# A change to a kernel

A Trainium2 kernel in Tile for eight cores. Each change is traced through the code before it is run; then its result is given, and at the end why.

## The inputs

From the reference program:

~~~python
kernel_name = 'mk_adj_preln_d1_adj_r2_b8da49'
_drawn_inputs = setup_float32
def setup_float32(seed: int=0):
    np.random.seed(seed)
    _w = jnp.asarray
    def _rec_inputs():
        import jax
        import jax.numpy as jnp
        _gk = jax.random.key(0)
        x = 7.22e-05 + 1 * jax.random.normal(jax.random.fold_in(_gk, 1), (32, 256, 1024), jnp.float32)
        _w = (1.0 + jnp.arange(256, dtype=jnp.float32)) ** (-0.5)
        _w = _w / _w.mean()
        _pij = jnp.clip(0.0078125 * _w[:, None] * _w[None, :], 0.0, 1.0)
        _a = jax.random.uniform(jax.random.fold_in(_gk, 2), (256, 256)) < _pij
        _a = jnp.logical_or(_a, jnp.swapaxes(_a, -1, -2))
        _a = jnp.logical_or(_a, jnp.eye(256, dtype=bool))
        _af = _a.astype(jnp.float32)
        _af = _af * jax.random.uniform(jax.random.fold_in(_gk, 3), (256, 256), jnp.float32, 0.05, 0.0885215)
        adj = _af
        return (x, adj)
    x, adj = _rec_inputs()
    def _L0_gnn_setup():
        import jax, jax.numpy as jnp
        import numpy as np
        B, S, N = (8, 256, 1024)
        HID = 256
        K = 8
        def _construct_adj(x, k):
            Bn, Sn, Nn = x.shape
            fv = x.mean(axis=1)
            nf = fv / jnp.linalg.norm(fv, axis=1, keepdims=True)
            sim = nf[:, :, None] * nf[:, None, :]
            kk = min(k, Nn - 1)
            _, idx = jax.lax.top_k(sim, kk + 1)
            idx = idx[..., 1:]
            b_ix = jnp.arange(Bn)[:, None, None]
            r_ix = jnp.arange(Nn)[None, :, None]
            adj = jnp.zeros((Bn, Nn, Nn), x.dtype).at[b_ix, r_ix, idx].set(1.0)
            adj = jnp.maximum(adj, jnp.swapaxes(adj, 1, 2))
            d = jnp.arange(Nn)
            adj = adj.at[:, d, d].set(1.0)
            return adj
        def _gc(x, adj, W, b):
            deg = adj.sum(axis=2, keepdims=True)
            deg = jnp.where(deg == 0, jnp.ones_like(deg), deg)
            h = x @ W.T + b
            return jnp.einsum('bij,bjh->bih', adj / deg, h)
        key = jax.random.key(0)
        k0, k1, k2 = jax.random.split(key, 3)
        x = jax.random.normal(k0, (B, S, N), jnp.float32)
        W1 = jax.random.normal(k1, (HID, S), jnp.float32) * 0.02
        b1 = jnp.zeros((HID,), jnp.float32)
        W2 = jax.random.normal(k2, (S, HID), jnp.float32) * 0.02
        b2 = jnp.zeros((S,), jnp.float32)
        return {'x': x, 'W1': W1, 'b1': b1, 'W2': W2, 'b2': b2}
    _L0_gnn_all = _L0_gnn_setup()
    _L0_gnn_in = {k: v for k, v in _L0_gnn_all.items() if k in ('b1', 'b2')}
    del _L0_gnn_all
    return {'x': x, 'adj': adj, 'L0_gnn_b1': _L0_gnn_in['b1'], 'L0_gnn_b2': _L0_gnn_in['b2']}
def setup_float32(seed=0):
    import zlib
    import numpy as np
    out = dict(_drawn_inputs(seed))
    spreads = {'L0_gnn_b1': (0.0, 0.555), 'L0_gnn_b2': (0.0, 0.1)}
    factors = {}
    for name, (base, spread) in spreads.items():
        noise = np.random.default_rng([zlib.crc32(name.encode()), seed]).standard_normal(out[name].shape)
        drawn = base * np.exp(spread * noise) if base else spread * noise
        out[name] = jnp.asarray(drawn.astype(out[name].dtype))
    for name, factor in factors.items():
        out[name] = (out[name] * factor).astype(out[name].dtype)
    return out
def setup_inputs():
    return {k: jnp.asarray(v).astype(jnp.bfloat16) for k, v in setup_float32(0).items()}
~~~

## The kernel

This version passes the check below.

~~~python
from concourse import mybir
from concourse.masks import make_identity
from concourse.replica_groups import (
    CoreAddress,
    get_dma_mask_from_physical,
    logical_to_physical_core_id,
)
ACT = mybir.ActivationFunctionType
OP = mybir.AluOpType
BF = mybir.dt.bfloat16
F32 = mybir.dt.float32
NB = 4
EPS = 1e-5
BIG = 1.0e30
LOWEST = -3.0e38
N_WARM = 12
def input_shard_spec():
    return {"x": (("core_a", "core_b", "hbm"), None, None)}
def kernel(tc, ins, outs):
    nc = tc.nc
    x, adj, b1, b2 = ins["x"], ins["adj"], ins["L0_gnn_b1"], ins["L0_gnn_b2"]
    out = outs[0]
    v, s, g, t = nc.vector, nc.scalar, nc.gpsimd, nc.tensor
    with (
        tc.sbuf_pool(name="const", bufs=1) as cp,
        tc.sbuf_pool(name="big", bufs=1) as bp,
        tc.sbuf_pool(name="work", bufs=2) as wp,
        tc.psum_pool(name="pp", bufs=4) as pp,
        tc.psum_pool(name="pq", bufs=2) as pq,
        tc.psum_pool(name="sm", bufs=1) as sm,
    ):
        xs = [bp.tile([128, 2, 1024], BF, name=f"x{b}") for b in range(NB)]
        os_ = [bp.tile([128, 2, 1024], BF, name=f"o{b}") for b in range(NB)]
        recv = [bp.tile([128, 7, 2, 1024], BF, name=f"rv{b}") for b in range(NB)]
        w = cp.tile([128, 2, 256], BF, name="w")
        bb = cp.tile([128, 2, 2], BF, name="bb")
        ident = cp.tile([128, 128], BF, name="ident")
        delta = cp.tile([8, 8], F32, name="delta")
        half = cp.tile([8, 128], F32, name="half")
        sel = cp.tile([8, 8, 128], BF, name="sel")
        eps = cp.tile([128, 1], F32, name="eps")
        tiny = cp.tile([128, 1], F32, name="tiny")
        zeros = cp.tile([128, 512], BF, name="zeros")
        bias = cp.tile([128, 2, 2], F32, name="bias")
        wt = cp.tile([128, 2, 256], BF, name="wt")
        ws = cp.tile([128, 2, 256], BF, name="ws")
        rz = [cp.tile([128, 2, 64], BF, name=f"rz{i}") for i in range(2)]
        mt2 = [cp.tile([128, 8, 2], BF, name=f"mt{i}") for i in range(2)]
        with (
            tc.manual_schedule(),
            tc.collective(
                replica_groups=[list(range(8))], shared_outs=[rv[:] for rv in recv], sems=7 * NB
            ) as cc,
        ):
            for st in range(2):
                nc.sync.dma_start(out=xs[0][:, st, 0:512], in_=x[0, st * 128 : (st + 1) * 128, 0:512])
                s.dma_start(out=xs[0][:, st, 512:1024], in_=x[0, st * 128 : (st + 1) * 128, 512:1024])
            nc.sync.dma_start(out=w[:], in_=adj.rearrange("(a p) n -> p a n", p=128))
            for b in range(1, NB):
                nc.sync.dma_start(out=xs[b][:], in_=x[b].rearrange("(a p) n -> p a n", p=128))
            v.memset(eps[:], EPS)
            s.activation(out=tiny[:], in_=eps[:], func=ACT.Sqrt)
            s.dma_start(out=bb[:, 0, :], in_=b1.rearrange("(a p) -> p a", p=128))
            s.dma_start(out=bb[:, 1, :], in_=b2.rearrange("(a p) -> p a", p=128))
            v.memset(zeros[:], 0.0)
            for i in range(2):
                v.memset(rz[i][:], 0.0)
                v.memset(mt2[i][:], 1.0)
            v.memset(half[:], 0.5)
            make_identity(nc, ident[:])
            g.tensor_copy(out=delta[:], in_=ident[0:8, 0:8])
            g.tensor_scalar(
                out=sel[:],
                in0=ident[0:8, 0:8].unsqueeze(2).to_broadcast([8, 8, 128]),
                scalar1=-BIG, scalar2=None, op0=OP.mult,
            )
            for _ in range(N_WARM):
                wm = pq.tile([128, 512], F32, name="wm", tag="pq")
                t.matmul(wm[:], zeros[:, 0:128], zeros[:], start=True, stop=True)
            wtp = sm.tile([128, 2, 256], BF, name="wtp", tag="misc")
            st6s, mvs = {}, {}
            def bn(b, st, h):
                if (b, 0) not in st6s:
                    st6s[b, 0] = wp.tile([128, 2, 2, 6], F32, name="st6")
                    mvs[b] = wp.tile([128, 2, 2], F32, name="mv")
                v.bn_stats(out=st6s[b, 0][:, st, h, :], in_=xs[b][:, st, h * 512 : (h + 1) * 512])
                st6s.setdefault(b, set()).add((st, h))
            def bn_missing(b, st):
                done = st6s.get(b, set())
                for h in range(2):
                    if (st, h) not in done:
                        bn(b, st, h)
            def compute(b):
                xb, ob = xs[b], os_[b]
                rzb, mt = rz[b % 2], mt2[b % 2]
                def fill(st, h):
                    if b + 1 < NB:
                        bn(b + 1, st, h)
                u = wp.tile([128, 2, 1024], BF, name="u")
                sd = wp.tile([128, 2], F32, name="sd")
                r = wp.tile([128, 2], F32, name="r")
                wr = wp.tile([128, 2, 256], BF, name="wr")
                bn_missing(b, 0)
                mv = mvs[b]
                def aggr(st):
                    v.bn_aggr(out=mv[:, st, :], in_=st6s[b, 0][:, st, :, :])
                    s.activation(
                        out=sd[:, st : st + 1], in_=mv[:, st, 1:2], func=ACT.Sqrt, bias=eps[:], scale=1.0
                    )
                def mk_u(st):
                    v.tensor_scalar(
                        out=u[:, st, :], in0=xb[:, st, :], scalar1=mv[:, st, 0:1], scalar2=mv[:, st, 0:1],
                        op0=OP.max, op1=OP.subtract,
                    )
                def mk_r(st):
                    with nc.allow_low_precision(reason="bf16 matmul operand"):
                        v.reciprocal(
                            out=rzb[:, st, 0:64:9], in_=sd[:, st : st + 1].to_broadcast([128, 8])
                        )
                    v.reciprocal(out=r[:, st : st + 1], in_=sd[:, st : st + 1])
                def mk_wr(st):
                    v.tensor_scalar(
                        out=wr[:, st, :], in0=wt[:, st, :], scalar1=r[:, st : st + 1], scalar2=1.0 / 9.0,
                        op0=OP.mult, op1=OP.mult,
                    )
                aggr(0)
                bn_missing(b, 1)
                if b == 0:
                    for a in range(2):
                        for c in range(2):
                            t.transpose(
                                wtp[:, c, a * 128 : (a + 1) * 128], w[:, a, c * 128 : (c + 1) * 128], ident[:]
                            )
                    s.activation(out=wt[:], in_=wtp[:], func=ACT.Copy)
                mk_u(0)
                aggr(1)
                mk_r(0)
                mk_u(1)
                mk_wr(0)
                mk_r(1)
                mk_wr(1)
                if b == 0:
                    s.activation(out=ws[:], in_=wtp[:], func=ACT.Copy, scale=1.0 / 9.0)
                f8 = sm.tile([8, 128], F32, name="f8", tag="f8")
                def mk_f8(st):
                    for q in range(8):
                        t.matmul(
                            f8[:], rzb[:, st, q * 8 : q * 8 + 8], u[:, st, q * 128 : (q + 1) * 128],
                            start=(st == 0 and q == 0), stop=(st == 1 and q == 7),
                        )
                p1 = {}
                def mk_p1(st):
                    for h in range(2):
                        for kt in range(2):
                            if st == 0:
                                p1[kt, h] = pp.tile([128, 512], F32, name="p1", tag="pp")
                            t.matmul(
                                p1[kt, h][:], wr[:, st, kt * 128 : (kt + 1) * 128],
                                u[:, st, h * 512 : (h + 1) * 512],
                                start=(st == 0), stop=False, skip_group_check=True,
                            )
                mk_f8(0)
                mk_p1(0)
                mk_f8(1)
                c16 = wp.tile([8, 16], F32, name="c16")
                f8b = wp.tile([8, 128], F32, name="f8b")
                v.max(out=c16[:, 0:8], in_=f8[:])
                v.match_replace(out=f8b[:], in_to_replace=c16[:, 0:8], in_values=f8[:], imm_value=LOWEST)
                v.max(out=c16[:, 8:16], in_=f8b[:])
                dd = wp.tile([8, 8, 10], F32, name="dd")
                v.tensor_tensor(
                    out=dd[:], in0=c16[:, 0:10].unsqueeze(1).to_broadcast([8, 8, 10]),
                    in1=delta[:].unsqueeze(2).to_broadcast([8, 8, 10]), op=OP.mult,
                )
                misc = sm.tile([128, 512], F32, name="misc", tag="misc")
                ft = misc[:, 0:8]
                rr = misc[:, 32:112]
                ss = misc[:, 128:132].rearrange("p (a b) -> p a b", a=2)
                e1p = misc[:, 144:146]
                qp = misc[0:8, 256:512]
                p1s = wp.tile([128, 8, 256], BF, name="p1s")
                for qq in range(4):
                    pt = pq.tile([128, 2, 256], F32, name="pt", tag="pq")
                    for i in range(2):
                        q = qq * 2 + i
                        for st in range(2):
                            t.matmul(
                                pt[:, i, :], u[:, st, q * 128 : (q + 1) * 128], wr[:, st, :],
                                start=(st == 0), stop=(st == 1),
                            )
                        for st in range(2):
                            t.matmul(
                                ft[:, q : q + 1], u[:, st, q * 128 : (q + 1) * 128], rzb[:, st, 0:1],
                                start=(st == 0), stop=(st == 1),
                            )
                    s.activation(out=p1s[:, qq * 2 : qq * 2 + 2, :], in_=pt[:], func=ACT.Copy)
                t.matmul(rr, half[:], dd[:].rearrange("p a b -> p (a b)"), start=True, stop=True)
                mk_p1(1)
                v16 = wp.tile([128, 16], F32, name="v16")
                rb = wp.tile([128, 80], F32, name="rb")
                v.max(out=v16[:, 0:8], in_=rr)
                v.match_replace(out=rb[:], in_to_replace=v16[:, 0:8], in_values=rr, imm_value=LOWEST)
                v.max(out=v16[:, 8:16], in_=rb[:])
                thr = wp.tile([128, 2], F32, name="thr")
                v.tensor_tensor(out=thr[:], in0=v16[:, 0:16:8], in1=v16[:, 1:16:8], op=OP.add)
                gt = wp.tile([128, 8], F32, name="gt")
                g8 = wp.tile([8, 128], F32, name="g8")
                m8 = wp.tile([8, 128], BF, name="m8")
                v.tensor_scalar(out=gt[:], in0=ft, scalar1=thr[:, 0:1], scalar2=None, op0=OP.is_lt)
                v.tensor_scalar(out=g8[:], in0=f8[:], scalar1=thr[0:8, 0:1], scalar2=None, op0=OP.is_lt)
                v.scalar_tensor_tensor(
                    out=mt[:, :, 0], in0=ft, scalar=thr[:, 1:2], in1=gt[:], op0=OP.is_gt, op1=OP.mult
                )
                v.scalar_tensor_tensor(
                    out=m8[:], in0=f8[:], scalar=thr[0:8, 1:2], in1=g8[:], op0=OP.is_gt, op1=OP.mult
                )
                mbd = wp.tile([8, 8, 128], BF, name="mbd")
                g.tensor_tensor(
                    out=mbd[:], in0=m8[:].unsqueeze(1).to_broadcast([8, 8, 128]),
                    in1=ident[0:8, 0:8].unsqueeze(2).to_broadcast([8, 8, 128]), op=OP.mult,
                )
                for kt in range(2):
                    for q in range(8):
                        t.matmul(
                            ss[:, kt, :], p1s[:, q, kt * 128 : (kt + 1) * 128], mt[:, q, :],
                            start=(q == 0), stop=(q == 7),
                        )
                for h in range(2):
                    for kt in range(2):
                        for q in range(4):
                            t.matmul(
                                p1[kt, h][:, q * 128 : (q + 1) * 128], sel[:, h * 4 + q, :], m8[:],
                                start=False, stop=(q == 3), skip_group_check=True,
                            )
                fill(0, 0)
                if b == 0:
                    v.tensor_copy(out=bias[:], in_=bb[:])
                d1 = wp.tile([128, 2], F32, name="d1")
                ht = wp.tile([128, 2], F32, name="ht")
                h8 = wp.tile([128, 2], BF, name="h8")
                wv = wp.tile([128, 2], F32, name="wv")
                e1 = wp.tile([128, 2], F32, name="e1")
                v.tensor_tensor(out=d1[:], in0=ss[:, :, 0], in1=bias[:, 0, :], op=OP.add)
                v.scalar_tensor_tensor(
                    out=ht[:], in0=ss[:, :, 1], scalar=9.0 / 1024.0, in1=bias[:, 0, :],
                    op0=OP.mult, op1=OP.add,
                )
                h1 = wp.tile([128, 2, 1024], BF, name="h1")
                sums = wp.tile([128, 2, 2], F32, name="sums")
                def relu(h):
                    s.activation(
                        out=h1[:, 0, h * 512 : (h + 1) * 512], in_=p1[0, h][:], func=ACT.Relu,
                        bias=d1[:, 0:1], accum_out=sums[:, 0, h : h + 1],
                    )
                    v.scalar_tensor_tensor(
                        out=h1[:, 1, h * 512 : (h + 1) * 512], in0=p1[1, h][:], scalar=d1[:, 1:2],
                        in1=zeros[:], op0=OP.add, op1=OP.max, accum_out=sums[:, 1, h : h + 1],
                    )
                relu(0)
                v.tensor_scalar(out=h8[:], in0=ht[:], scalar1=0.0, scalar2=8.0, op0=OP.max, op1=OP.mult)
                for so in range(2):
                    for kt in range(2):
                        t.matmul(
                            e1p[:, so : so + 1], ws[:, kt, so * 128 : (so + 1) * 128], h8[:, kt : kt + 1],
                            start=(kt == 0), stop=(kt == 1),
                        )
                relu(1)
                v.tensor_scalar(
                    out=wv[:], in0=h8[:], scalar1=9.0 / 1024.0 - 1.0, scalar2=None, op0=OP.mult
                )
                ts_ = wp.tile([128, 2], F32, name="ts")
                v.tensor_tensor(out=ts_[:], in0=sums[:, :, 0], in1=sums[:, :, 1], op=OP.add)
                v2 = wp.tile([128, 2, 8], BF, name="v2")
                v.scalar_tensor_tensor(
                    out=v2[:], in0=ts_[:].unsqueeze(2).to_broadcast([128, 2, 8]), scalar=9.0 / 1024.0,
                    in1=wv[:].unsqueeze(2).to_broadcast([128, 2, 8]), op0=OP.mult, op1=OP.add,
                )
                v.tensor_tensor(out=e1[:], in0=e1p, in1=bias[:, 1, :], op=OP.add)
                p2 = {}
                def mk_p2(h):
                    hs = slice(h * 512, (h + 1) * 512)
                    for so in range(2):
                        pool, tag = (pq, "pq") if h == 0 else (pp, "pp")
                        p2[so, h] = pool.tile([128, 512], F32, name="p2", tag=tag)
                        for kt in range(2):
                            t.matmul(
                                p2[so, h][:], ws[:, kt, so * 128 : (so + 1) * 128], h1[:, kt, hs],
                                start=(kt == 0), stop=False,
                            )
                        if h == 0:
                            t.matmul(p2[so, h][:], ident[:], xb[:, so, hs], start=False, stop=False)
                mk_p2(0)
                mk_p2(1)
                for kt in range(2):
                    t.matmul(qp, v2[:, kt, :], ws[:, kt, :], start=(kt == 0), stop=(kt == 1))
                qs = wp.tile([8, 256], BF, name="qs")
                s.activation(out=qs[:], in_=qp, func=ACT.Copy)
                fill(0, 1)
                for so in range(2):
                    for h in range(2):
                        t.matmul(
                            p2[so, h][:], qs[:, so * 128 : (so + 1) * 128],
                            mbd[:, h * 4 : h * 4 + 4, :].rearrange("p a b -> p (a b)"),
                            start=False, stop=True,
                        )
                for so in range(2):
                    s.activation(
                        out=ob[:, so, 0:512], in_=p2[so, 0][:], func=ACT.Identity, bias=e1[:, so : so + 1]
                    )
                    v.scalar_tensor_tensor(
                        out=ob[:, so, 512:1024], in0=p2[so, 1][:], scalar=e1[:, so : so + 1],
                        in1=xb[:, so, 512:1024], op0=OP.add, op1=OP.add,
                    )
            def ship(b):
                for arm in tc.SwitchCoreId([mybir.EngineType.Pool, mybir.EngineType.SP], n=128):
                    me = arm.logical % 8
                    base = arm.logical - me
                    phys = [logical_to_physical_core_id(base + q, arm.node_id_4) for q in range(8)]
                    if me == 0:
                        if b == 0:
                            cc.wait_entry_barrier(synchronizes=[])
                        masks = [get_dma_mask_from_physical(phys[q], phys[0]) for q in range(8)]
                        for so in range(2):
                            nc.sync.dma_start(
                                out=out[b, so * 128 : (so + 1) * 128, :], in_=os_[b][:, so, :]
                            )
                        for q in range(1, 8):
                            cc.wait_inc(
                                cc.sems[b * 7 + q - 1], 2 * masks[q].bit_count(),
                                acquire=[recv[b][:, q - 1]],
                            )
                            nc.sync.dma_start(
                                out=out[q * NB + b].rearrange("(a p) n -> p a n", p=128),
                                in_=recv[b][:, q - 1],
                            )
                    else:
                        dst = CoreAddress.from_physical(phys[0])
                        mask = get_dma_mask_from_physical(phys[me], phys[0])
                        for so in range(2):
                            cc.remote_dma(
                                recv[b][:, me - 1, so, :], os_[b][:, so, :],
                                remote_sem=cc.sems[b * 7 + me - 1],
                                pid=dst.pnc, routing_id=dst.rid, dma_engine_mask=mask,
                            )
            for b in range(NB):
                compute(b)
                ship(b)
~~~

## The check

Each version is built for the chip and then run in the instruction-level simulator with its race detector on. The run must end, and the outputs must be finite and agree with the reference within bounds. A version can fail by a data race, a semaphore race, a deadlock, NaN or inf, wrong values, a read of memory that it has not written, or a refusal by the build. The simulator fills memory that was never written with NaN and refuses most reads of bytes that still belong to an earlier tile. Tile gives a tile its slot at its first write; tiles of one tag take their slots in the order in which the code first writes them, while other ready work may be reordered; a deadlock over slots is found when the kernel is built. The race detector takes semaphore waits and drains, with what follows from them, as order. Queue order serves between TensorE's matmuls and transposes, except in the row-tile case below; on another engine it does not order a compute instruction's write after an earlier compute instruction's read, whatever the distance. It also counts as data races, when nothing orders them, two engines on one PSUM bank and 32-partition quadrant, reads included; two matmuls from different row tiles of one tiling mode into one bank and quadrant; and two Pool instructions in which different Q7 cores both read or both write the same 16 partitions, the cores being counted from each operand's start partition. A wait on an engine's compute instruction covers its earlier compute instructions. Most reads of SBUF or PSUM bytes last written under another tensor's name are refused, padding included.

## Change 1, to the kernel above

~~~diff
--- before.py
+++ after.py
@@ -13,7 +13,7 @@
 EPS = 1e-5
 BIG = 1.0e30
 LOWEST = -3.0e38
-N_WARM = 12
+N_WARM = 7
 def input_shard_spec():
     return {"x": (("core_a", "core_b", "hbm"), None, None)}
 def kernel(tc, ins, outs):
@@ -35,16 +35,17 @@
         w = cp.tile([128, 2, 256], BF, name="w")
         bb = cp.tile([128, 2, 2], BF, name="bb")
         ident = cp.tile([128, 128], BF, name="ident")
-        delta = cp.tile([8, 8], F32, name="delta")
-        half = cp.tile([8, 128], F32, name="half")
-        sel = cp.tile([8, 8, 128], BF, name="sel")
+        delta = cp.tile([128, 8], F32, name="delta")
+        par = cp.tile([128, 2], F32, name="par")
+        half = cp.tile([128, 128], F32, name="half")
+        sel = cp.tile([128, 2, 128], BF, name="sel")
         eps = cp.tile([128, 1], F32, name="eps")
         tiny = cp.tile([128, 1], F32, name="tiny")
         zeros = cp.tile([128, 512], BF, name="zeros")
         bias = cp.tile([128, 2, 2], F32, name="bias")
         wt = cp.tile([128, 2, 256], BF, name="wt")
         ws = cp.tile([128, 2, 256], BF, name="ws")
-        rz = [cp.tile([128, 2, 64], BF, name=f"rz{i}") for i in range(2)]
+        rz = [cp.tile([128, 2, 2, 32], BF, name=f"rz{i}") for i in range(2)]
         mt2 = [cp.tile([128, 8, 2], BF, name=f"mt{i}") for i in range(2)]
         with (
             tc.manual_schedule(),
@@ -68,15 +69,20 @@
                 v.memset(mt2[i][:], 1.0)
             v.memset(half[:], 0.5)
             make_identity(nc, ident[:])
-            g.tensor_copy(out=delta[:], in_=ident[0:8, 0:8])
-            g.tensor_scalar(
-                out=sel[:],
-                in0=ident[0:8, 0:8].unsqueeze(2).to_broadcast([8, 8, 128]),
+            quad = ident[:].rearrange("p (i m) -> p i m", i=4)[:, :, 0:2]
+            v.tensor_copy(out=delta[:].rearrange("p (i j) -> p i j", i=4), in_=quad)
+            v.tensor_reduce(
+                out=par[:], in_=quad.rearrange("p i j -> p j i"), axis=mybir.AxisListType.X, op=OP.max
+            )
+            v.tensor_scalar(
+                out=sel[:], in0=par[:].unsqueeze(2).to_broadcast([128, 2, 128]),
                 scalar1=-BIG, scalar2=None, op0=OP.mult,
             )
-            for _ in range(N_WARM):
-                wm = pq.tile([128, 512], F32, name="wm", tag="pq")
-                t.matmul(wm[:], zeros[:, 0:128], zeros[:], start=True, stop=True)
+            def warm(n):
+                for _ in range(n):
+                    wm = pq.tile([128, 512], F32, name="wm", tag="pq")
+                    t.matmul(wm[:], zeros[:, 0:128], zeros[:], start=True, stop=True)
+            warm(N_WARM)
             wtp = sm.tile([128, 2, 256], BF, name="wtp", tag="misc")
             st6s, mvs = {}, {}
             def bn(b, st, h):
@@ -112,12 +118,12 @@
                         out=u[:, st, :], in0=xb[:, st, :], scalar1=mv[:, st, 0:1], scalar2=mv[:, st, 0:1],
                         op0=OP.max, op1=OP.subtract,
                     )
-                def mk_r(st):
+                def mk_rz(st):
                     with nc.allow_low_precision(reason="bf16 matmul operand"):
                         v.reciprocal(
-                            out=rzb[:, st, 0:64:9], in_=sd[:, st : st + 1].to_broadcast([128, 8])
+                            out=rzb[:, st].rearrange("p j m -> p (j m)")[:, 0:64:33],
+                            in_=sd[:, st : st + 1].to_broadcast([128, 2]),
                         )
-                    v.reciprocal(out=r[:, st : st + 1], in_=sd[:, st : st + 1])
                 def mk_wr(st):
                     v.tensor_scalar(
                         out=wr[:, st, :], in0=wt[:, st, :], scalar1=r[:, st : st + 1], scalar2=1.0 / 9.0,
@@ -132,22 +138,27 @@
                                 wtp[:, c, a * 128 : (a + 1) * 128], w[:, a, c * 128 : (c + 1) * 128], ident[:]
                             )
                     s.activation(out=wt[:], in_=wtp[:], func=ACT.Copy)
+                    warm(3)
+                mk_rz(0)
+                aggr(1)
                 mk_u(0)
-                aggr(1)
-                mk_r(0)
                 mk_u(1)
+                mk_rz(1)
+                v.reciprocal(out=r[:], in_=sd[:])
                 mk_wr(0)
-                mk_r(1)
                 mk_wr(1)
                 if b == 0:
                     s.activation(out=ws[:], in_=wtp[:], func=ACT.Copy, scale=1.0 / 9.0)
-                f8 = sm.tile([8, 128], F32, name="f8", tag="f8")
+                f8 = sm.tile([128, 128], F32, name="f8", tag="f8")
                 def mk_f8(st):
-                    for q in range(8):
-                        t.matmul(
-                            f8[:], rzb[:, st, q * 8 : q * 8 + 8], u[:, st, q * 128 : (q + 1) * 128],
-                            start=(st == 0 and q == 0), stop=(st == 1 and q == 7),
-                        )
+                    for j in range(2):
+                        for i in range(4):
+                            q = 2 * i + j
+                            t.matmul(
+                                f8[32 * i : 32 * i + 32, :], rzb[:, st, j, :],
+                                u[:, st, q * 128 : (q + 1) * 128],
+                                start=(st == 0 and j == 0), stop=(st == 1 and j == 1),
+                            )
                 p1 = {}
                 def mk_p1(st):
                     for h in range(2):
@@ -160,26 +171,27 @@
                                 start=(st == 0), stop=False, skip_group_check=True,
                             )
                 mk_f8(0)
-                mk_p1(0)
                 mk_f8(1)
-                c16 = wp.tile([8, 16], F32, name="c16")
-                f8b = wp.tile([8, 128], F32, name="f8b")
+                c16 = wp.tile([128, 16], F32, name="c16")
+                f8s = wp.tile([128, 128], F32, name="f8s")
+                f8b = wp.tile([128, 128], F32, name="f8b")
+                s.activation(out=f8s[:], in_=f8[:], func=ACT.Copy)
                 v.max(out=c16[:, 0:8], in_=f8[:])
                 v.match_replace(out=f8b[:], in_to_replace=c16[:, 0:8], in_values=f8[:], imm_value=LOWEST)
                 v.max(out=c16[:, 8:16], in_=f8b[:])
-                dd = wp.tile([8, 8, 10], F32, name="dd")
+                dd = wp.tile([128, 8, 10], F32, name="dd")
                 v.tensor_tensor(
-                    out=dd[:], in0=c16[:, 0:10].unsqueeze(1).to_broadcast([8, 8, 10]),
-                    in1=delta[:].unsqueeze(2).to_broadcast([8, 8, 10]), op=OP.mult,
+                    out=dd[:], in0=c16[:, 0:10].unsqueeze(1).to_broadcast([128, 8, 10]),
+                    in1=delta[:].unsqueeze(2).to_broadcast([128, 8, 10]), op=OP.mult,
                 )
                 misc = sm.tile([128, 512], F32, name="misc", tag="misc")
                 ft = misc[:, 0:8]
                 rr = misc[:, 32:112]
                 ss = misc[:, 128:132].rearrange("p (a b) -> p a b", a=2)
                 e1p = misc[:, 144:146]
-                qp = misc[0:8, 256:512]
+                qp = misc[:, 256:512]
                 p1s = wp.tile([128, 8, 256], BF, name="p1s")
-                for qq in range(4):
+                def mk_p1t(qq):
                     pt = pq.tile([128, 2, 256], F32, name="pt", tag="pq")
                     for i in range(2):
                         q = qq * 2 + i
@@ -188,13 +200,14 @@
                                 pt[:, i, :], u[:, st, q * 128 : (q + 1) * 128], wr[:, st, :],
                                 start=(st == 0), stop=(st == 1),
                             )
-                        for st in range(2):
-                            t.matmul(
-                                ft[:, q : q + 1], u[:, st, q * 128 : (q + 1) * 128], rzb[:, st, 0:1],
-                                start=(st == 0), stop=(st == 1),
-                            )
                     s.activation(out=p1s[:, qq * 2 : qq * 2 + 2, :], in_=pt[:], func=ACT.Copy)
+                mk_p1t(0)
+                mk_p1t(1)
+                t.matmul(ft, f8s[:], delta[:], start=True, stop=True)
+                mk_p1t(2)
                 t.matmul(rr, half[:], dd[:].rearrange("p a b -> p (a b)"), start=True, stop=True)
+                mk_p1t(3)
+                mk_p1(0)
                 mk_p1(1)
                 v16 = wp.tile([128, 16], F32, name="v16")
                 rb = wp.tile([128, 80], F32, name="rb")
@@ -204,20 +217,15 @@
                 thr = wp.tile([128, 2], F32, name="thr")
                 v.tensor_tensor(out=thr[:], in0=v16[:, 0:16:8], in1=v16[:, 1:16:8], op=OP.add)
                 gt = wp.tile([128, 8], F32, name="gt")
-                g8 = wp.tile([8, 128], F32, name="g8")
-                m8 = wp.tile([8, 128], BF, name="m8")
+                g8 = wp.tile([128, 128], F32, name="g8")
+                m8 = wp.tile([128, 128], BF, name="m8")
                 v.tensor_scalar(out=gt[:], in0=ft, scalar1=thr[:, 0:1], scalar2=None, op0=OP.is_lt)
-                v.tensor_scalar(out=g8[:], in0=f8[:], scalar1=thr[0:8, 0:1], scalar2=None, op0=OP.is_lt)
+                v.tensor_scalar(out=g8[:], in0=f8s[:], scalar1=thr[:, 0:1], scalar2=None, op0=OP.is_lt)
                 v.scalar_tensor_tensor(
                     out=mt[:, :, 0], in0=ft, scalar=thr[:, 1:2], in1=gt[:], op0=OP.is_gt, op1=OP.mult
                 )
                 v.scalar_tensor_tensor(
-                    out=m8[:], in0=f8[:], scalar=thr[0:8, 1:2], in1=g8[:], op0=OP.is_gt, op1=OP.mult
-                )
-                mbd = wp.tile([8, 8, 128], BF, name="mbd")
-                g.tensor_tensor(
-                    out=mbd[:], in0=m8[:].unsqueeze(1).to_broadcast([8, 8, 128]),
-                    in1=ident[0:8, 0:8].unsqueeze(2).to_broadcast([8, 8, 128]), op=OP.mult,
+                    out=m8[:], in0=f8s[:], scalar=thr[:, 1:2], in1=g8[:], op0=OP.is_gt, op1=OP.mult
                 )
                 for kt in range(2):
                     for q in range(8):
@@ -225,13 +233,18 @@
                             ss[:, kt, :], p1s[:, q, kt * 128 : (kt + 1) * 128], mt[:, q, :],
                             start=(q == 0), stop=(q == 7),
                         )
-                for h in range(2):
-                    for kt in range(2):
-                        for q in range(4):
-                            t.matmul(
-                                p1[kt, h][:, q * 128 : (q + 1) * 128], sel[:, h * 4 + q, :], m8[:],
-                                start=False, stop=(q == 3), skip_group_check=True,
-                            )
+                def add_rows(dst, lhs):
+                    for j in range(2):
+                        for flip in range(2):
+                            for i in range(4):
+                                a, h = (i + flip) % 2, i // 2
+                                q = (2 * i + j) % 4
+                                t.matmul(
+                                    dst[a, h][:, q * 128 : (q + 1) * 128], lhs(a, j, slice(32 * i, 32 * i + 32)),
+                                    m8[32 * i : 32 * i + 32, :],
+                                    start=False, stop=(j == 1), skip_group_check=True,
+                                )
+                add_rows(p1, lambda a, j, rows: sel[rows, j, :])
                 fill(0, 0)
                 if b == 0:
                     v.tensor_copy(out=bias[:], in_=bb[:])
@@ -270,10 +283,9 @@
                 )
                 ts_ = wp.tile([128, 2], F32, name="ts")
                 v.tensor_tensor(out=ts_[:], in0=sums[:, :, 0], in1=sums[:, :, 1], op=OP.add)
-                v2 = wp.tile([128, 2, 8], BF, name="v2")
+                v2 = wp.tile([128, 2], BF, name="v2")
                 v.scalar_tensor_tensor(
-                    out=v2[:], in0=ts_[:].unsqueeze(2).to_broadcast([128, 2, 8]), scalar=9.0 / 1024.0,
-                    in1=wv[:].unsqueeze(2).to_broadcast([128, 2, 8]), op0=OP.mult, op1=OP.add,
+                    out=v2[:], in0=ts_[:], scalar=9.0 / 1024.0, in1=wv[:], op0=OP.mult, op1=OP.add
                 )
                 v.tensor_tensor(out=e1[:], in0=e1p, in1=bias[:, 1, :], op=OP.add)
                 p2 = {}
@@ -292,17 +304,15 @@
                 mk_p2(0)
                 mk_p2(1)
                 for kt in range(2):
-                    t.matmul(qp, v2[:, kt, :], ws[:, kt, :], start=(kt == 0), stop=(kt == 1))
-                qs = wp.tile([8, 256], BF, name="qs")
-                s.activation(out=qs[:], in_=qp, func=ACT.Copy)
+                    t.matmul(
+                        qp, v2[:, kt : kt + 1].to_broadcast([128, 128]), ws[:, kt, :],
+                        start=(kt == 0), stop=(kt == 1),
+                    )
+                qs = wp.tile([128, 2, 256], BF, name="qs")
+                s.activation(out=qs[:, 0, :], in_=qp, func=ACT.Copy, scale=par[:, 0:1])
+                v.tensor_scalar(out=qs[:, 1, :], in0=qp, scalar1=par[:, 1:2], scalar2=None, op0=OP.mult)
                 fill(0, 1)
-                for so in range(2):
-                    for h in range(2):
-                        t.matmul(
-                            p2[so, h][:], qs[:, so * 128 : (so + 1) * 128],
-                            mbd[:, h * 4 : h * 4 + 4, :].rearrange("p a b -> p (a b)"),
-                            start=False, stop=True,
-                        )
+                add_rows(p2, lambda a, j, rows: qs[rows, j, a * 128 : (a + 1) * 128])
                 for so in range(2):
                     s.activation(
                         out=ob[:, so, 0:512], in_=p2[so, 0][:], func=ACT.Identity, bias=e1[:, so : so + 1]
~~~

### Trace

1. The hunks in order, without judgement.
   - `N_WARM` goes from 12 to 7. `delta`, `half`, `sel` and `rz` change shape, and `par` is new.
   - The setup of `delta` and `sel` moves from `g` to `v`. `warm(n)` wraps the warm-up matmuls (tag `pq`).
   - `mk_r` becomes `mk_rz`, and `r` is written by one reciprocal. `aggr(1)` moves ahead of `mk_u(0)`.
   - `f8` becomes [128,128], filled by four column tiles. `f8s` is new, and `c16`, `f8b`, `dd` grow to 128 partitions.
   - `ft` now comes from one fp32 matmul. `mk_p1(0)` moves behind the `pt` groups.
   - `g8` and `m8` grow to 128 partitions, and `mbd` disappears.
   - `add_rows` replaces the mask matmuls on `p1` and the correction matmuls on `p2`.
   - `v2` loses its 8 columns, `qp` covers 128 partitions, and `qs` becomes [128,2,256].

2. Setup values. `quad` is `ident` columns 32i+{0,1}. Viewed as (i j), `delta[p, 2i+j]` is 1 exactly where p = 32i+j. `par[p, j]` is the max over i, so it is 1 where p mod 32 = j. `sel[p, j, :]` is then -1e30 on those rows and zero elsewhere. `make_identity` fills all of `ident`, and all three writes cover their whole tiles before use. With `g` gone from this path, each reader's dependency on `delta` and `sel` is on a `v` write, which Tile tracks. `half` is memset whole.

3. `rz` and `mk_rz`. `rzb[:, st]` has 2×32 = 64 elements, and slice 0:64:33 picks 0 and 33, that is (j=0, m=0) and (j=1, m=1). That is two elements, matching `to_broadcast([128, 2])`. The rest stays zero from the memset. `aggr(0)` wrote `sd[:,0]` before `mk_rz(0)`, and `aggr(1)` precedes both `mk_rz(1)` and `v.reciprocal(out=r[:], in_=sd[:])`. Every byte is written before it is read.

4. `mk_f8`. For i=0, j=0 the output is `f8[0:32,:]` with q=0; for i=3, j=1 it is `f8[96:128,:]` with q=7. Does `start` in one quadrant wipe another's group? The Trainium skill's PSUM page makes the zero region a bank times the quadrants written, so the four groups are independent. Each quadrant starts once, at st=0, j=0, and ends at st=1, j=1. K is 128 for all of them, so only column tiles differ, and the row group is the same; the banks are shared on disjoint quadrants. Row 32i+j receives the feature of q=2i+j, and the other 30 rows are finite zeros. All 128 partitions are written.

5. Selection on 128 partitions. Zero rows give `c16` values of 0, and after `match_replace` there are still 120 zeros, so they stay finite. `dd` multiplies them by `delta` zero. `half` times `dd` sums over 128 rows but only one row per column is nonzero, so `rr` is as before. `ft = f8s^T @ delta` gives `ft[n, 2i+j] = f8s[32i+j, n]`. It is an fp32 operand pair, both from SBUF, written into `misc`. `f8s` is produced by `s.activation` while `v.max` also reads bank `f8`: two engines, one bank. Tile serializes same-bank pairs of different engines within a tensor, so that pair is ordered.

6. Slots. `mk_p1t` fills four `pt` tiles in tag `pq` with two buffers. PE order is pt0, pt1, ft, pt2, rr, pt3. `ft` needs `f8s`, which ACT issues before the `p1s` copies, and pt2 needs the copy of pt0. ACT reaches both without needing a later matmul. `misc` is first written by `ft`; its predecessor `wtp` was last read by the `ws` activation, issued earlier on ACT. `p1` takes four `pp` slots after the previous batch's `p2` reads. No cycle appears.

7. `add_rows` on `p1`. Operands are `sel[32i:32i+32, j, :]` and `m8[32i:32i+32, :]`, K=32, M=128, so each matmul sits on row tile i and writes all four quadrants of its bank. Running j=0:
   - flip=0: i=0 → `p1[0,0]` q=0; i=1 → `p1[1,0]` q=2; i=2 → `p1[0,1]` q=0; i=3 → `p1[1,1]` q=2.
   - flip=1: i=0 → `p1[1,0]` q=0; i=1 → `p1[0,0]` q=2; i=2 → `p1[1,1]` q=0; i=3 → `p1[0,1]` q=2.

   The arithmetic is right: q = (2i+j) mod 4 and h = i//2 cover each column block once per bank.

8. Are the writes to one bank ordered? Bank `p1[0,0]` is written by row tile 0 (flip=0, i=0) and then by row tile 1 (flip=1, i=1), five matmuls later. At j=1, row tile 0 comes again with q=1, then row tile 1 with q=3. Columns 0:128 and 256:384 are disjoint, but the bank and quadrants are the same. Within one group of four consecutive matmuls the banks differ, which keeps neighbours apart, but nothing else separates the flips.

9. Could a wait supply the order? `m8` and `sel` are ready before the first of the sixteen matmuls, and no other engine touches `p1` between them. All sixteen are on TensorE, and Tile gives two TensorE instructions queue order only. The Trainium skill's PSUM page says different row tiles may not access one bank at the same time, that software must synchronise them, and that such a pair was measured to raise a collision. The stated check accepts queue order between TensorE instructions except across row tiles. Issue spacing is therefore no order. These are same-mode tiles (32 rows by 128 columns), so the pair is exactly the counted kind. The finding is an unordered bank conflict on all four `p1` banks, at b=0.

10. `add_rows` on `p2`, the same walk: `p2[0,0]` gets row tile 0 then row tile 1, again with only queue order. The earlier full-array `mk_p2` matmuls are another mode. The values are otherwise right: `v2` broadcast to 128 columns puts the same `qp` row on every partition, and `qs[:, j, :]` is scaled by `par[:, j]`, keeping only row 32i+j. `qp` is read by ACT and by DVE, a same-bank pair that Tile serializes.

11. Remaining places. `mbd` has no reader left. SBUF shrinks by `mbd` and `sel` and grows by small tiles, so space is no concern. Operand starts 0/32/64/96 are legal row tiles. `stop=(j == 1)` comes on slices with `skip_group_check=True`; for `p2` the groups were opened without that flag, and how that is treated is not printed.

12. Weighing. Values, initialisation and slots hold up. The conflict in steps 8 to 10 depends on no schedule: the pair (row tile 0, row tile 1) into `p1[0,0]` lacks any semaphore in every build. It is met in the first `compute(0)`, before the `p2` repeat. The expected result is a report of a data race on a PSUM bank; an objection to group flags is the lesser possibility.

Verdict before the run: it fails with a data race (chance of passing: 10 in 100).

### Result

The version failed with a data race.

~~~text
concourse.bass_interp.WorkerRaceCondition: Worker process crashed during simulation: 1 (exit code 1), 2 (exit code 1), 3 (exit code 1), 4 (exit code 1), 5 (exit code 1), 6 (exit code 1), 7 (exit code 1), 8 (exit code 1)
Worker 1 raised bass_rust.PsumBankConflict: PSUM bank conflict (core 0): PE WRITE(p1_275) and the earlier PE WRITE(p1_275) both use PSUM bank 3, partitions 0-31, and nothing orders them: the earlier instruction is PE instruction #146 and engine PE is only synchronized with PE instructions through #94. PSUM collision: two Tensor Engine matmuls from different row tiles (stationary operands at SBUF partitions 32 and 0, tiling mode 32x128) write the same PSUM bank quadrant (partitions 0-127 and 0-127) without ordering. The PE array runs different row tiles of one tiling mode concurrently; on trn2  [cut]
Prior Instruction I-316 :  PE Matmult out=[dt.float32@p1_275_set+256:[[512, 128], [1, 128]]] in=[dt.bfloat16@m8_294_set+4096:[[128, 32], [1, 128]], dt.bfloat16@sel_130_set+8192:[[256, 32], [1, 128]]] start_tensor_calc=False stop_tensor_calc=False tile_size=(32, 128) tile_position=(32, 0) ldweights=False  layer=timed_kernel
Current Instruction I-319 :  PE Matmult out=[dt.float32@p1_275_set:[[512, 128], [1, 128]]] in=[dt.bfloat16@m8_294_set:[[128, 32], [1, 128]], dt.bfloat16@sel_130_set:[[256, 32], [1, 128]]] start_tensor_calc=False stop_tensor_calc=False tile_size=(32, 128) tile_position=(0, 0) ldweights=False  layer=timed_kernel
Prior Instruction Traceback:
File "kernel.py", line 356, in kernel
compute(b)
File "kernel.py", line 247, in compute
add_rows(p1, lambda a, j, rows: sel[rows, j, :])
File "kernel.py", line 242, in add_rows
t.matmul(
~~~

## Why change 1 failed

Another version passed the same check. Against the failing version (the hunks that bear on the fault; 4 others are left out):

~~~diff
--- before.py
+++ after.py
@@ -151,13 +152,13 @@
                     s.activation(out=ws[:], in_=wtp[:], func=ACT.Copy, scale=1.0 / 9.0)
                 f8 = sm.tile([128, 128], F32, name="f8", tag="f8")
                 def mk_f8(st):
-                    for j in range(2):
-                        for i in range(4):
-                            q = 2 * i + j
-                            t.matmul(
-                                f8[32 * i : 32 * i + 32, :], rzb[:, st, j, :],
+                    for j in range(4):
+                        for grp in range(4):
+                            q = 4 * (grp // 2) + j
+                            t.matmul(
+                                f8[32 * grp : 32 * grp + 32, :], rzb[:, st, j, :],
                                 u[:, st, q * 128 : (q + 1) * 128],
-                                start=(st == 0 and j == 0), stop=(st == 1 and j == 1),
+                                start=(st == 0 and j == 0), stop=(st == 1 and j == 3),
                             )
                 p1 = {}
                 def mk_p1(st):
@@ -233,18 +234,19 @@
                             ss[:, kt, :], p1s[:, q, kt * 128 : (kt + 1) * 128], mt[:, q, :],
                             start=(q == 0), stop=(q == 7),
                         )
-                def add_rows(dst, lhs):
-                    for j in range(2):
-                        for flip in range(2):
-                            for i in range(4):
-                                a, h = (i + flip) % 2, i // 2
-                                q = (2 * i + j) % 4
-                                t.matmul(
-                                    dst[a, h][:, q * 128 : (q + 1) * 128], lhs(a, j, slice(32 * i, 32 * i + 32)),
-                                    m8[32 * i : 32 * i + 32, :],
-                                    start=False, stop=(j == 1), skip_group_check=True,
-                                )
-                add_rows(p1, lambda a, j, rows: sel[rows, j, :])
+                for j in range(4):
+                    for grp in range(4):
+                        h, a = grp // 2, grp % 2
+                        rows = slice(32 * grp, 32 * grp + 32)
+                        t.matmul(
+                            p1[a, h][:, j * 128 : (j + 1) * 128], sel[rows, j, :], m8[rows, :],
+                            start=False, stop=True, skip_group_check=True,
+                        )
+                mb = wp.tile([128, 4, 128], BF, name="mb")
+                g.tensor_tensor(
+                    out=mb[:], in0=m8[:].unsqueeze(1).to_broadcast([128, 4, 128]),
+                    in1=par[:].unsqueeze(2).to_broadcast([128, 4, 128]), op=OP.mult,
+                )
                 fill(0, 0)
                 if b == 0:
                     v.tensor_copy(out=bias[:], in_=bb[:])
@@ -297,22 +299,34 @@
                         for kt in range(2):
                             t.matmul(
                                 p2[so, h][:], ws[:, kt, so * 128 : (so + 1) * 128], h1[:, kt, hs],
-                                start=(kt == 0), stop=False,
+                                start=(kt == 0), stop=False, skip_group_check=True,
                             )
                         if h == 0:
-                            t.matmul(p2[so, h][:], ident[:], xb[:, so, hs], start=False, stop=False)
+                            t.matmul(
+                                p2[so, h][:], ident[:], xb[:, so, hs], start=False, stop=False,
+                                skip_group_check=True,
+                            )
                 mk_p2(0)
                 mk_p2(1)
                 for kt in range(2):
-                    t.matmul(
-                        qp, v2[:, kt : kt + 1].to_broadcast([128, 128]), ws[:, kt, :],
-                        start=(kt == 0), stop=(kt == 1),
-                    )
-                qs = wp.tile([128, 2, 256], BF, name="qs")
-                s.activation(out=qs[:, 0, :], in_=qp, func=ACT.Copy, scale=par[:, 0:1])
-                v.tensor_scalar(out=qs[:, 1, :], in0=qp, scalar1=par[:, 1:2], scalar2=None, op0=OP.mult)
+                    for grp in range(4):
+                        a = grp % 2
+                        t.matmul(
+                            qp[32 * grp : 32 * grp + 32, :], v2[:, kt : kt + 1].to_broadcast([128, 32]),
+                            ws[:, kt, a * 128 : (a + 1) * 128],
+                            start=(kt == 0), stop=(kt == 1),
+                        )
+                qs = wp.tile([128, 128], BF, name="qs")
+                s.activation(out=qs[:], in_=qp, func=ACT.Copy)
                 fill(0, 1)
-                add_rows(p2, lambda a, j, rows: qs[rows, j, a * 128 : (a + 1) * 128])
+                for j in range(4):
+                    for grp in range(4):
+                        h, a = grp // 2, grp % 2
+                        rows = slice(32 * grp, 32 * grp + 32)
+                        t.matmul(
+                            p2[a, h][:, j * 128 : (j + 1) * 128], qs[rows, :], mb[rows, j, :],
+                            start=False, stop=True, skip_group_check=True,
+                        )
                 for so in range(2):
                     s.activation(
                         out=ob[:, so, 0:512], in_=p2[so, 0][:], func=ACT.Identity, bias=e1[:, so : so + 1]
~~~

The message reports two matmuls of `add_rows(p1, ...)`. I-316 reads `m8` at +4096 = 32·128, so i=1, and writes at +256, so q=2. I-319 reads `m8` at +0, so i=0, and writes at +0, q=0. With `a, h = (i + flip) % 2, i // 2`, the pair i=1/flip=0 and i=0/flip=1 both give a=1, h=0: `p1[1, 0]`, three matmuls apart. Row tiles 32 and 0, mode 32x128, thus write one bank on all four quadrants. PE is synchronized only through #94, while the prior is #146.

The deciding rule, from the message and the PSUM page, is that TensorE queue order does not cover different row tiles of one tiling mode that write the same bank and quadrant. Disjoint columns do not help. In the passing kernel the mask matmuls read `sel` and `m8` on rows 0–7 only, one row tile.

The repair's `h, a = grp // 2, grp % 2` with `rows` from `grp` gives each bank one row tile. The `f8` loop supplies this by `q = 4 * (grp // 2) + j`, so groups of equal h hold the same features. The `p2` loop uses the same mapping. This cures the fault.

A chip is at risk too: the PSUM page measured error 1004 for such pairs at four or more fp32 columns, and here there are 128. This exact spacing is not run.

The trace in hindsight. Steps 7 to 9 decided it: the hand-run loop puts two row tiles into each bank with only queue order between them. The pair chosen in steps 8 and 12, `p1[0,0]` five matmuls apart, conflicts too, but `p1[1,0]`, also listed in step 7, is met first, at three.

Step 6 is loose in "`p1` takes four `pp` slots after the previous batch's `p2` reads". Only two `p2` tiles use `pp`; the other two slots last held `p1` tiles. The order it states still holds, since VectorE writes the next batch's `u` and `wr`, which `mk_p1` reads, behind its reads of those `p2` tiles.

Step 11's doubt about `stop` flags: the build let this version through to simulation, which stopped at `p1`, before the `p2` repeat. The second conflict, on `p2` in step 10, is not run here; the passing version lacks it.

To carry over. When K=32 matmuls replace ones from a single row tile, list for each PSUM bank and quadrant which start partitions feed it in one tiling mode; two different ones need real synchronisation, whatever their columns or the number of matmuls between.
